# A change to a kernel

A Trainium2 kernel in raw Bass. Each change is traced through the code before it is run; then its result is given, and at the end why.

## The inputs

From the reference program:

~~~python
kernel_name = 'mk_gnn_ffn_d2_gnn_r8_6d3f58'
~~~

The reference program's inputs, by name, type and shape:

~~~text
x: float32 [1250, 512]
src: int32 [41250]
dst: int32 [41250]
edge_attr_512: float32 [41250, 512]
L0_gnn_Wm: float32 [512, 512]
L0_gnn_bm: float32 [512]
L0_gnn_Wu: float32 [512, 1024]
L0_gnn_bu: float32 [512]
L0_gnn_gamma: float32 [512]
L0_gnn_beta: float32 [512]
L0_ffn_router_w: float32 [8, 512]
L0_ffn_w1_all: float32 [8, 256, 512]
L0_ffn_b1_all: float32 [8, 256]
L0_ffn_w2_all: float32 [8, 512, 256]
L0_ffn_b2_all: float32 [8, 512]
L1_gnn_eps: float32 []
L1_gnn_W1: float32 [512, 1024]
L1_gnn_b1: float32 [1024]
L1_gnn_g1: float32 [1024]
L1_gnn_be1: float32 [1024]
L1_gnn_W2: float32 [1024, 512]
L1_gnn_b2: float32 [512]
L1_gnn_g2: float32 [512]
L1_gnn_be2: float32 [512]
L1_ffn_gfc1_w: float32 [512, 512]
L1_ffn_gfc1_b: float32 [512]
L1_ffn_gfc2_w: float32 [8, 512]
L1_ffn_gfc2_b: float32 [8]
L1_ffn_W1: float32 [256, 512]
L1_ffn_b1: float32 [256]
L1_ffn_W2: float32 [512, 256]
L1_ffn_b2: float32 [512]
L1_ffn_ln_g: float32 [512]
L1_ffn_ln_b: float32 [512]
L1_ffn_tv_W1: float32 [8, 256, 512]
L1_ffn_tv_b1: float32 [8, 256]
L1_ffn_tv_W2: float32 [8, 512, 256]
L1_ffn_tv_b2: float32 [8, 512]
L1_ffn_tv_ln_g: float32 [8, 512]
L1_ffn_tv_ln_b: float32 [8, 512]
~~~

## The kernel

This version passes the check below. Parts that the changes do not touch are left out, as marked.

~~~python
from contextlib import ExitStack
import concourse.bass as bass
from concourse import mybir
F32 = mybir.dt.float32
F32R = mybir.dt.float32r
F16 = mybir.dt.float16
BF16 = mybir.dt.bfloat16
I32 = mybir.dt.int32
U32 = mybir.dt.uint32
ALU = mybir.AluOpType
ACT = mybir.ActivationFunctionType
AX = mybir.AxisListType.X
P = 128
NODES, D, EDGES = 1250, 512, 41250
TILES, TP = 10, 125
KT = D // P
GROUP = 4
SLOTS = 3
WIN = 20
# ... lines 20 to 22 left out
NPAD = 1280
# ... lines 24 to 27 left out
HOT = 32
SIDE = 13
TO_INT = 12582912.0
EXPERTS, FF = 8, 256
# ... lines 32 to 34 left out
COLS = [(0, 417), (417, 417), (834, 416)]
NC3 = len(COLS)
ADDED_LAST = 2
SPANS = [(0, 500), (500, 500), (1000, 250)]
# ... lines 39 to 47 stand in the diff
NVEC = _at
def psum_jobs():
    jobs = [("joint_w", k) for k in range(KT)] + [("joint_b",)]
    jobs += [("deg", q) for q in range(3)]
    jobs += [("agg_in", 0, c, f) for c in range(NC3) for f in range(2)]
    jobs += [("deg_T",)]
    jobs += [("agg_in", 1, c, f) for c in range(NC3) for f in range(2)]
# ... lines 55 to 67 stand in the diff
    jobs += [("up", h, c) for h in range(8) for c in range(NC3)]
    jobs += [("down", o, c) for o in range(KT) for c in range(NC3)]
    jobs += [("gin_T", t) for t in range(BANKS)] + h3_jobs()
    jobs += [("gates",)] + [("rows", r) for r in range(3)] + [("b1m",)]
# ... lines 72 to 74 left out
def h3_jobs():
    jobs = []
    hidden = [("gate_hidden", o, c) for c in range(NC3) for o in range(KT)]
# ... lines 78 to 84 left out
def norm_calls():
    calls = [("h0", t) for t in range(TILES)]
    for t in range(TILES):
        calls += [("update", t), ("x1", t)]
# ... lines 89 to 95 stand in the diff
        def sb(name, shape, dt=F32):
            return ctx.enter_context(nc.sbuf_tensor(name, shape, dt))
        def sem(name):
            return ctx.enter_context(nc.semaphore(name))
        XR = sb("X", [P, TILES * D])
        H = sb("H", [TP, TILES, D])
        HT = sb("HT", [P, KT, NODES])
# ... lines 103 to 105 left out
        U = sb("U", [P, 8 * NODES])
        W = sb("W", [P, 8192])
        rows = sb("rows", [TP, 3, D])
        with nc.sbuf_tensor("hi", [P, GROUP, D], F32R) as hi, nc.sbuf_tensor("lo", [P, GROUP, D], F32R) as lo:
            pass
        spare = sb("spare", [P, 2 * GROUP * D])
        ident = sb("ident", [P, P])
        vec = sb("vec", [P, NVEC])
# ... lines 114 to 117 left out
        def view(region, at, parts, *shape):
            n = 1
            for s in shape:
                n *= s
            v = region[0:parts, at:at + n]
            if len(shape) == 2:
                return v.rearrange("p (a b) -> p a b", a=shape[0])
            return v
        X = view(XR, 0, TP, TILES, D)
        ZT = view(U, 0, P, KT, NPAD)
        UP = KT * NPAD
# ... lines 129 to 152 left out
        covers = view(U, 7768, BATCHES, BATCHES)
        joint_w = view(U, UP, P, KT, D)
        joint_b = view(W, 0, TP, D)
# ... lines 156 to 174 stand in the diff
        eyeps = view(U, UP + 4700, TP, TP)
        w_msg = view(W, 0, P, KT, D)
# ... lines 177 to 184 stand in the diff
        gfc1 = view(late, 8192, P, KT, D)
        ffn_w1 = view(late, 10240, P, KT * FF)
        ffn_w2 = view(late, 11264, P, 2 * D)
# ... lines 188 to 195 left out
        psum = [ctx.enter_context(nc.psum_tensor(f"psum{b}", [P, 512], F32)) for b in range(BANKS)]
# ... lines 197 to 206 left out
        zeros = sb("zeros", [P, D], BF16)
# ... lines 208 to 220 left out
        pair_b1 = small[:, 74:78]
# ... lines 222 to 228 left out
        def Q(t):
            return job_number[t]
        idx_in, x_in, vec_in, wmsg_in, wupd_in, rows_in = (sem(n) for n in (
            "idx_in", "x_in", "vec_in", "wmsg_in", "wupd_in", "rows_in"))
        consts = sem("consts")
# ... lines 234 to 241 left out
        keys_ready = [sem(f"keys_ready{s}") for s in range(SLOTS)]
        hot_ready = [sem(f"hot_ready{s}") for s in range(SLOTS)]
        sums_full = [sem(f"sums_full{s}") for s in range(SLOTS)]
        sums_copied = [sem(f"sums_copied{s}") for s in range(SLOTS)]
        sums_T = [sem(f"sums_T{s}") for s in range(SLOTS)]
        counts_full = [sem(f"counts_full{s}") for s in range(SLOTS)]
        flushed = [sem(f"flushed{s}") for s in range(SLOTS)]
        bank_full = [sem(f"bank_full{b}") for b in range(BANKS)]
        bank_free = [sem(f"bank_free{b}") for b in range(BANKS)]
# ... lines 251 to 260 stand in the diff
        h1_ready, pair_b1_set = sem("h1_ready"), sem("pair_b1_set")
        logits_in, exp_done, gate_ready = sem("logits_in"), sem("exp_done"), sem("gate_ready")
        xh_done, bias_done = sem("xh_done"), sem("bias_done")
        over_ready = sem("over_ready")
        split_hi, split_lo, split_used = sem("split_hi"), sem("split_lo"), sem("split_used")
        h2_ready, h3_ready = sem("h2_ready"), sem("h3_ready")
        up_norm, up_done = sem("up_norm"), sem("up_done")
        down_norm, down_done = sem("down_norm"), sem("down_done")
        gsum_done, ghm_ready, g_ready = sem("gsum_done"), sem("ghm_ready"), sem("g_ready")
# ... lines 270 to 273 left out
        class Place:
            def __init__(self, eng, with_base=False):
                self.eng = eng
                self.batch, self.step, self.steps, self.more = (
                    eng.alloc_register(n) for n in ("batch", "step", "steps", "more"))
                eng.reg_mov(self.batch, 0)
                eng.reg_mov(self.step, 0)
                self.load()
            def at(self):
                return self.eng.snap(self.batch, min_val=0, max_val=ROWS_IN - 1)
            def load(self):
                self.eng.reg_load(self.steps, rng[0:1, bass.ds(self.at(), 1)])
            def advance(self):
                eng = self.eng
                eng.reg_add(self.step, self.step, 1)
                eng.reg_sub(self.more, self.steps, self.step)
                eng.reg_alu(self.more, self.more, 1, ALU.min)
                eng.reg_mul(self.step, self.step, self.more)
                eng.reg_add(self.batch, self.batch, 1)
                eng.reg_sub(self.batch, self.batch, self.more)
                self.load()
        def rounds(eng):
            eng.wait_ge(rng_ready, 1)
            return eng.value_load(rng[0:1, TABLE:TABLE + 1], min_val=BATCHES // SLOTS, max_val=VISITS_MAX)
        def wait_converted(eng, s):
# ... lines 299 to 304 stand in the diff
        def emptied(eng, job):
            n = Q(job)
            eng.wait_ge(bank_free[n % BANKS], n // BANKS + 1)
        def spans_under(c, w, spans):
            return [q for q, (c0, w0) in enumerate(spans) if c0 < c + w and c < c0 + w0]
        def bank(job):
            return psum[Q(job) % BANKS]
        def frees(ins, job):
            ins.then_inc(bank_free[Q(job) % BANKS], 1)
# ... lines 314 to 322 left out
        def _(sp):
# ... lines 324 to 357 left out
            with sp.If(many > 0):
                sp.dma_start(counts, late[0:TP, :]).then_inc(counts_stored, 16)
                sp.wait_ge(counts_stored, 16)
            sp.sem_inc(counts_safe, 1)
            with sp.If(many > 0):
                for s in range(TILES):
                    wait_converted(sp, s)
                sp.dma_start(late[0:TP, :], counts).then_inc(counts_restored, 16)
                sp.wait_ge(counts_restored, 16)
# ... lines 367 to 388 stand in the diff
            sp.dma_start(ffn_w1, a["ffn_w1"]).then_inc(landed["tv_w1"], 16)
            sp.dma_start(ffn_w2, a["ffn_w2"]).then_inc(landed["tv_w1"], 16)
            full(sp, ("down", KT - 1, NC3 - 1))
            sp.dma_start(tv_rows, a["tv_rows"]).then_inc(landed["ffn_small"], 16)
            sp.dma_start(gfc2, a["gfc2"]).then_inc(landed["ffn_small"], 16)
            sp.dma_start(gfc2_b, a["gfc2_b"]).then_inc(landed["ffn_small"], 16)
            sp.dma_start(tv_w2, a["tv_w2"]).then_inc(landed["tv_w2"], 16)
# ... lines 396 to 403 left out
        def _(pl):
# ... lines 405 to 407 left out
            pl.affine_select(out=ident[:, :], in_=ident[:, :], compare_op=ALU.not_equal, fill=1.0, base=0,
                             pattern=[[-1, P]], channel_multiplier=1).then_inc(consts, 1)
            pl.iota(step_base, pattern=[[WIN, STEPS]], base=0, channel_multiplier=0,
                    allow_small_or_imprecise_dtypes=True).then_inc(consts, 1)
            pl.iota(iota_src, pattern=[[1, TP]], base=0, channel_multiplier=0,
                    allow_small_or_imprecise_dtypes=True).then_inc(consts, 1)
            pl.iota(iota_key, pattern=[[QSTEP, TILES], [1, WIN]], base=0, channel_multiplier=0,
                    allow_small_or_imprecise_dtypes=True).then_inc(consts, 1)
            pl.iota(iota_dst, pattern=[[1, HOT]], base=0, channel_multiplier=0,
# ... lines 417 to 422 stand in the diff
            pl.wait_ge(vec_in, 32)
            pl.tensor_scalar(eps1, eps_in, 1.0, None, ALU.add).then_inc(pool, 1)
            def inv_std(name, i):
                pl.wait_ge(var_ready, norm_number[name, i] + 1)
# ... lines 427 to 430 left out
                pl.tensor_tensor(o, v, minus_half[0:v.shape[0], :], ALU.pow).then_inc(inv_std_ready, 1)
            def scale_and_shift(name, t):
                inv_std(name, t)
                pl.wait_ge(inv_std_ready, norm_number[name, t] + 1)
                pl.tensor_tensor(ln_nb[:, t:t + 1], ln_nm[:, t:t + 1], ln_rs[:, t:t + 1], ALU.mult).then_inc(shift_ready, 1)
            for t in range(TILES):
                scale_and_shift("h0", t)
            pl.wait_ge(counts_safe, 1)
            for s in range(TILES):
                if CONVERT[s] == "pool":
                    to, ex = in_place(s)
                    pl.tensor_copy(to, ex).then_inc(converted["pool"], 1)
# ... lines 443 to 451 stand in the diff
                pl.wait_ge(h2_ready, t + 1)
                pl.tensor_tensor(X[:, t, :], X[:, t, :], H[:, t, :], ALU.add).then_inc(xh_done, 1)
            for name, n_out in (("up", 8), ("down", KT)):
# ... lines 455 to 472 left out
        def _(ac):
# ... lines 474 to 525 left out
            for t in range(TILES + 2):
                if t < TILES:
                    ac.wait_ge(gelu_in, t + 1)
                    nc.scalar.activation(act_out[t % 2], upd[t % 2], ACT.Gelu).then_inc(gelu_done, 1)
                if t >= 2:
                    job = ("h1_T", t - 2)
# ... lines 532 to 558 stand in the diff
                        normalized(1, t, X[:, t, :], h2_ready)
                if k < TILES:
                    ac.wait_ge(h2_ready, k + 1)
# ... lines 562 to 619 left out
        def _(ve):
# ... lines 621 to 623 left out
            def did(ins):
                steps[0] += 1
                ins.then_inc(dve, 1)
            def settle():
                ve.wait_ge(dve, steps[0])
            def chain(ins):
                did(ins)
                settle()
# ... lines 632 to 769 left out
            for q, (c, w) in enumerate(COLS):
                for f in range(KT):
                    for span in spans_under(c, w, SPANS):
                        emptied(ve, ("agg_in", f // 2, span, f % 2))
# ... lines 774 to 779 stand in the diff
                g = act_out[(t - 1) % 2]
                if 1 <= t <= TILES:
                    ve.wait_ge(gelu_done, t)
                    chain(nc.vector.tensor_tensor(g, g, H[:, t - 1, :], ALU.add))
                    layer_norm_stats(g, t - 1)
                if t >= 2:
                    normalize(H[:, t - 2, :], X[:, t - 2, :], "x1", t - 2).then_inc(h1_ready, 1)
                if t < TILES:
# ... lines 788 to 792 left out
                    nc.vector.tensor_tensor(upd[t % 2], upd[t % 2], rows[:, 0, :], ALU.add).then_inc(gelu_in, 1)
                if 1 <= t <= TILES:
                    x = X[:, t - 1, :]
                    chain(normalize(g, g, "update", t - 1))
                    chain(nc.vector.tensor_tensor(g, g, rows[:, 1, :], ALU.mult))
# ... lines 798 to 846 stand in the diff
            for k in range(TILES - 1, 2 * TILES):
                split_half(1, k)
            for name, arr, n_out, normed, off, gv, bv in (("up", UT, 8, up_norm, 0, "g1", "be1"),
# ... lines 850 to 920 left out
        def _(pe):
# ... lines 922 to 924 left out
            def take(job, loops=0):
                n = Q(job)
                if n >= BANKS:
                    pe.wait_ge(bank_free[n % BANKS], loops + n // BANKS)
                return psum[n % BANKS]
            def fills(ins, job):
                ins.then_inc(bank_full[Q(job) % BANKS], 1)
            def product(job, out_ap, pairs, loops=0):
                take(job, loops)
                for i, (l, r) in enumerate(pairs):
                    mm = nc.tensor.matmul(out_ap, l, r, start=(i == 0), stop=(i == len(pairs) - 1))
                fills(mm, job)
# ... lines 937 to 1031 left out
            for r in range(2):
                counts_product("agg_in", 0, r)
                for q, (c, w) in enumerate(SPANS):
                    for f in range(2):
                        job = ("agg_in", r, q, f)
                        fills(nc.tensor.matmul(bank(job)[:, 0:1], zeros[:, 0:P], zeros[:, 0:1], start=False, stop=True,
                                               skip_group_check=True), job)
                if r == 0:
# ... lines 1040 to 1043 left out
                    for t in range(TILES):
                        mm = nc.tensor.matmul(b[0:TP, t:t + 1], degB[0:1, t * TP:(t + 1) * TP], ones[0:1, 0:1], start=True, stop=True)
                    fills(mm, job)
            for i in range(KT):
                emptied(pe, ("joint_w", i))
            emptied(pe, ("joint_b",))
            def transposed(job, t):
                b = take(job)
# ... lines 1052 to 1063 stand in the diff
                    pe.wait_ge(mean_ready, KT * (spans_under(t * TP, TP, COLS)[-1] + 1))
# ... lines 1065 to 1100 stand in the diff
                for i in range(min(4, TILES - 4 * q)):
                    mm = nc.tensor.transpose(b[0:EXPERTS, i * TP:(i + 1) * TP], gate[:, 4 * q + i, :], ident[0:TP, 0:TP])
                fills(mm, job)
            pe.wait_ge(landed["moe_b2"], 16)
            for q in range(3):
                emptied(pe, ("gate_T", q))
# ... lines 1107 to 1116 stand in the diff
                        for i in range(w // TP):
                            t = c // TP + i
                            mm = nc.tensor.matmul(bank(job)[:, i * TP:(i + 1) * TP], H[:, t, (2 * r + f) * P:(2 * r + f + 1) * P],
                                                  eyeps, start=False, stop=(i == w // TP - 1), skip_group_check=True)
                        fills(mm, job)
            pe.wait_ge(landed["w1"], 16)
# ... lines 1123 to 1134 left out
            for ks in (range(7), range(7, 8)):
                pe.wait_ge(up_done, ks[-1] + 1)
                for job in early:
                    _, o, q = job
# ... lines 1139 to 1213 left out
def kernel(**inputs):
# ... lines 1215 to 1218 left out
    def kxm(w):
        return np.ascontiguousarray(w.reshape(-1, P, w.shape[1]).transpose(1, 0, 2))
# ... lines 1221 to 1223 left out
    def cols(v):
        return v.reshape(-1, P).T
    f = {
        "x": g["x"],
        "edges": np.ascontiguousarray(np.concatenate([by_partition(g["dst"], g["dst"][-1]), by_partition(g["src"], SRC_PAD)], axis=1)),
        "edge_attr": np.concatenate([g["edge_attr_512"], np.zeros((ROWS_IN * GROUP * P - EDGES, D), np.float32)]),
# ... lines 1230 to 1240 stand in the diff
        "gfc1": kxm(g["L1_ffn_gfc1_w"].T), "gfc2": kxm(g["L1_ffn_gfc2_w"].T),
        "gfc2_b": g["L1_ffn_gfc2_b"].reshape(1, EXPERTS),
        "ffn_w1": kxm(g["L1_ffn_W1"].T).reshape(P, -1), "ffn_w2": kxm(g["L1_ffn_W2"].T).reshape(P, -1),
# ... lines 1244 to 1247 left out
    }
    nc = bacc.Bacc("TRN2", target_bir_lowering=False, num_devices=1)
    aps = {n: nc.dram_tensor(f"in_{n}", v.shape, mybir.dt.from_np(v.dtype), kind="ExternalInput").ap()
# ... lines 1251 to 1256 stand in the diff
~~~

## The check

Each version is built for the chip and then run in the instruction-level simulator with its race detector on. The run must end, and the outputs must be finite and agree with the reference within bounds. A version can fail by a data race, a semaphore race, a deadlock, NaN or inf, wrong values, a read of memory that it has not written, or a refusal by the build. The simulator fills memory that was never written with NaN and refuses most reads of bytes that still belong to an earlier tile.

## Change 1, to the kernel above

~~~diff
--- before.py
+++ after.py
@@ -39,9 +39,16 @@
 F32R_SAFE = 2048
 CONVERT = ("act", "dve", "act", "dve", "act", "dve", "act", "pool", "pool", "pool")
 BANKS = 8
+CHUNK = 384
+SUB = CHUNK // P
+EXPERT_ROWS = -(-NODES // CHUNK) * CHUNK
+SLOT_ROWS = (EXPERTS + 1) * EXPERT_ROWS
+CHUNKS_MAX = EXPERTS + (2 * NODES - EXPERTS) // CHUNK
+W1_COLS = KT * FF + 2
+FIRST_ROUTED = 7
 VEC = {}
 _at = 0
-for _name, _n in [("bm", 4), ("moe_b1", 16), ("b1", 8), ("g1", 8), ("be1", 8), ("b2", 4), ("g2", 4),
+for _name, _n in [("bm", 4), ("b1", 8), ("g1", 8), ("be1", 8), ("b2", 4), ("g2", 4),
                   ("be2", 4), ("gfc1_b", 4)]:
     VEC[_name] = (_at, _at + _n)
     _at += _n
@@ -55,13 +62,13 @@
     for t in range(TILES + 2):
         if t < TILES:
             jobs.append(("update", t))
+        if t == TILES - 1:
+            jobs.append(("router", 0))
         if t == TILES:
-            jobs.append(("router",))
+            jobs.append(("rank",))
         if t >= 2:
             jobs.append(("h1_T", t - 2))
-    for e in range(EXPERTS):
-        jobs += [("moe_hidden", e, m, c) for m in range(2) for c in range(NC3)]
-        jobs += [("moe_out", e, t) for t in range(TILES)]
+    jobs.append(("router", 1))
     jobs += [("gate_T", q) for q in range(3)]
     jobs += [("moe_bias", t) for t in range(TILES)]
     jobs += [("gin", r, c, f) for r in range(2) for c in range(NC3) for f in range(2)]
@@ -89,7 +96,7 @@
     calls += [("x2", t) for t in range(TILES)] + [("up", h) for h in range(8)] + [("down", h) for h in range(KT)]
     calls += [("x3", t) for t in range(TILES)] + [("y", t) for t in range(TILES)]
     return {call: n for n, call in enumerate(calls)}
-def gnn_ffn_kernel(nc, a, out, counts):
+def gnn_ffn_kernel(nc, a, out, counts, slots_in, slots_out):
     job_number = psum_jobs()
     norm_number = norm_calls()
     with ExitStack() as ctx:
@@ -156,19 +163,28 @@
         bmB = view(W, 7424, P, KT, P)
         degB = view(W, 6144, P, NODES)
         recB = view(XR, 0, P, NODES)
-        hidden = [view(U, s * 2 * NODES, P, 2, NODES) for s in range(2)]
-        gateT = view(U, 0, EXPERTS, NODES)
-        gate = view(U, UP + 2100, TP, TILES, EXPERTS)
-        probs = view(U, UP + 2200, TP, TILES, EXPERTS)
-        top_v = view(U, UP + 2300, TP, TILES, EXPERTS)
-        top_i = U[0:TP, UP + 2400:UP + 2480].bitcast(U32).rearrange("p (t e) -> p t e", t=TILES)
-        top_f = view(U, UP + 2500, TP, TILES, EXPERTS)
-        pick = view(U, UP + 2600, TP, TILES, EXPERTS)
-        pick2 = view(U, UP + 2700, TP, TILES, EXPERTS)
+        def route(at, *shape):
+            return view(W, 7396 + at, TP, *shape)
+        gateT = view(W, 2048, EXPERTS, NODES)
+        top_v = route(0, TILES, EXPERTS)
+        top_i = W[0:TP, 7396 + 80:7396 + 160].bitcast(U32).rearrange("p (t e) -> p t e", t=TILES)
+        top_f = route(160, TILES, 2)
+        pick = [route(180 + 80 * k, TILES, EXPERTS) for k in range(2)]
+        routed = W[0:TP, 7396 + 340:7396 + 380].bitcast(BF16).rearrange("p (t e) -> p t e", t=TILES)
+        ranked = [route(380 + 80 * k, TILES, EXPERTS) for k in range(2)]
+        rank_of = [route(540 + 10 * k, TILES) for k in range(2)]
+        place_of = [W[0:TP, 7396 + 560 + 10 * k:7396 + 570 + 10 * k].bitcast(I32) for k in range(2)]
+        gate = route(580, TILES, EXPERTS)
+        rtmp, rsum = route(660, TILES), route(670, TILES)
+        rw = route(680, 2, TILES)
+        chunk_hit = view(W, 7396 + 700, 1, EXPERTS, 4)
+        chunk_n = view(W, 7396 + 732, 1, EXPERTS)
+        rounds_f = view(W, 7396 + 740, 1, 1)
+        chunk_steps = view(W, 7396 + 744, TP, 4)
+        tri = sb("tri", [TP, TP], BF16)
+        ones_b = sb("ones_b", [TP, TP], BF16)
+        moe_n = sb("moe_n", [1, EXPERTS + 12], I32)
         iota8 = sb("iota8", [TP, EXPERTS])
-        rtmp = view(U, UP + 2810, TP, TILES)
-        rsum = view(U, UP + 2820, TP, TILES)
-        rw = view(U, UP + 2840, TP, 2, TILES)
         moe_b2 = view(U, UP + 4100, EXPERTS, D)
         router_w = sb("router_w", [P, KT, EXPERTS])
         UT = view(U, 0, P, 8, NODES)
@@ -177,8 +193,14 @@
         w_upd = view(W, 2048, P, 8, D)
         upd = [view(U, UP + 2048 + s * D, TP, D) for s in range(2)]
         act_out = [view(U, UP + 2048 + (2 + s) * D, TP, D) for s in range(2)]
-        moe_w1 = [view(U, UP + s * 1024, P, KT, FF) for s in range(2)]
+        moe_w1 = [U[:, UP:UP + W1_COLS], W[:, 4096:4096 + W1_COLS]]
         moe_w2 = [view(W, s * 1024, P, 2, D) for s in range(2)]
+        tok = [view(spare, s * SUB * D, P, SUB, D) for s in range(2)]
+        HTf = HT[:, :, :].rearrange("p k n -> p (k n)")
+        tokT = [view(HTf, s * KT * CHUNK, P, KT, CHUNK) for s in range(2)]
+        hidden = [view(U, s * 2 * CHUNK, P, 2, CHUNK) for s in range(2)]
+        moe_o = [view(U, 1536 + s * SUB * D, P, SUB, D) for s in range(2)]
+        back = [[view(U, t * D, TP, D), view(HTf, t * D, TP, D) if t < TILES - 1 else view(U, UP, TP, D)] for t in range(TILES)]
         w1 = view(W, 4096, P, KT, HID)
         w2 = view(W, 0, P, 8, D)
         tv_w1 = view(late, 0, P, EXPERTS, KT * FF)
@@ -251,10 +273,23 @@
         landed = {n: sem(f"{n}_landed") for n in (
             "router_w", "moe_b2", "w1", "w2", "tv_w1", "tv_w2", "ffn_small")}
         moe_in = [sem(f"moe_weights_landed{s}") for s in range(2)]
+        cleared, scattered, placed, picked = sem("slots_cleared"), sem("scattered"), sem("placed"), sem("picked")
+        chunks_ready = sem("chunks_ready")
+        tok_in = [sem(f"tok_landed{s}") for s in range(2)]
+        tok_T = [sem(f"tok_T{s}") for s in range(2)]
+        tokT_copied = [sem(f"tokT_copied{s}") for s in range(2)]
+        hid_full = [sem(f"hid_full{s}") for s in range(2)]
+        hid_ready = [sem(f"hid_ready{s}") for s in range(2)]
+        moe_full = [sem(f"moe_full{b}") for b in range(2)]
+        moe_copied = [sem(f"moe_copied{b}") for b in range(2)]
+        moe_stored = [sem(f"moe_stored{s}") for s in range(2)]
+        moe_landed, moe_drained = sem("moe_landed"), sem("moe_drained")
+        gathered = [sem(f"gathered{t}") for t in range(TILES)]
         cover_ready, cover_full = sem("cover_ready"), sem("cover_full")
         counts_done, counts_safe, counts_stored, counts_restored = (sem(n) for n in (
             "counts_done", "counts_safe", "counts_stored", "counts_restored"))
         converted = {n: sem(f"converted_by_{n}") for n in ("act", "dve", "pool")}
+        rank_full = sem("rank_full")
         var_ready, inv_std_ready = sem("var_ready"), sem("inv_std_ready")
         mean_ready, bmB_ready = sem("mean_ready"), sem("bmB_ready")
         gelu_in, gelu_done = sem("gelu_in"), sem("gelu_done")
@@ -299,6 +334,39 @@
             eng.wait_ge(converted[CONVERT[s]], CONVERT[0:s + 1].count(CONVERT[s]))
         def in_place(s):
             return AT3[:, s, 0:NODES], ATX[:, s, 0:NODES]
+        class Chunk:
+            def __init__(self, eng, name):
+                self.eng = eng
+                self.expert, self.part, self.parts, self.more = (
+                    eng.alloc_register(f"{name}_{n}") for n in ("expert", "part", "parts", "more"))
+                eng.reg_mov(self.expert, 0)
+                eng.reg_mov(self.part, 0)
+                self.load()
+            def load(self):
+                at = self.eng.snap(self.expert, min_val=0, max_val=EXPERTS + 8)
+                self.eng.reg_load(self.parts, moe_n[0:1, bass.ds(at, 1)])
+            def rows(self):
+                eng = self.eng
+                eng.reg_alu(self.more, self.expert, EXPERTS, ALU.min)
+                eng.reg_mul(self.more, self.more, EXPERT_ROWS // CHUNK)
+                eng.reg_add(self.more, self.more, self.part)
+                return eng.snap(eng.snap(self.more, min_val=0, max_val=SLOT_ROWS // CHUNK - 1) * CHUNK)
+            def weights(self):
+                eng = self.eng
+                eng.reg_alu(self.more, self.expert, EXPERTS - 1, ALU.min)
+                return eng.snap(self.more, min_val=0, max_val=EXPERTS - 1)
+            def advance(self):
+                eng = self.eng
+                eng.reg_add(self.part, self.part, 1)
+                eng.reg_sub(self.more, self.parts, self.part)
+                eng.reg_alu(self.more, self.more, 1, ALU.min)
+                eng.reg_mul(self.part, self.part, self.more)
+                eng.reg_add(self.expert, self.expert, 1)
+                eng.reg_sub(self.expert, self.expert, self.more)
+                self.load()
+        def chunk_rounds(eng):
+            eng.wait_ge(chunks_ready, 1)
+            return eng.value_load(moe_n[0:1, EXPERTS + 11:EXPERTS + 12], min_val=EXPERTS // 2, max_val=CHUNKS_MAX // 2)
         def full(eng, job, loops=0):
             n = Q(job)
             eng.wait_ge(bank_full[n % BANKS], loops + (n // BANKS + 1))
@@ -367,22 +435,49 @@
             sp.wait_ge(mean_ready, NC3 * KT)
             for t in range(TILES):
                 sp.dma_start(X[:, t, :], a["x"][t * TP:(t + 1) * TP, :]).then_inc(x_in, 16)
+            sp.dma_start(slots_in.rearrange("(p r) (h d) -> p (r h) d", p=P, h=2), zeros[:, :].bitcast(F32).unsqueeze(1)
+                         .broadcast_to([P, 2 * SLOT_ROWS // P, D // 2])).then_inc(cleared, 16)
             sp.wait_ge(gelu_in, TILES)
+            sp.dma_start(moe_b2, a["moe_b2"]).then_inc(landed["moe_b2"], 16)
+            def load_weights(s, chunk):
+                e = chunk.weights()
+                sp.dma_start(moe_w1[s], a["moe_w1"][bass.ds(e, 1), :, :].rearrange("e p n -> p (e n)")).then_inc(moe_in[s], 16)
+                sp.dma_start(moe_w2[s], a["moe_w2"][bass.ds(e, 1), :, :, :].rearrange("e p k f -> p (e k) f")).then_inc(moe_in[s], 16)
+            def load_tokens(s, chunk):
+                sp.dma_start(tok[s], slots_in[bass.ds(chunk.rows(), CHUNK), :].rearrange("(p r) d -> p r d", p=P))\
+                  .then_inc(tok_in[s], 16)
+            n_rounds = chunk_rounds(sp)
+            ahead, done = Chunk(sp, "ahead"), Chunk(sp, "done")
             for s in range(2):
-                sp.dma_start(moe_w1[s], a["moe_w1"][s]).then_inc(moe_in[s], 16)
-                sp.dma_start(moe_w2[s], a["moe_w2"][s]).then_inc(moe_in[s], 16)
+                sp.sem_inc(moe_stored[s], 16)
+            load_weights(0, ahead)
+            sp.wait_ge(scattered, 16 * 2 * TILES)
+            load_tokens(0, ahead)
+            ahead.advance()
+            load_tokens(1, ahead)
+            load_weights(1, ahead)
+            ahead.advance()
+            with sp.Fori(0, n_rounds) as i:
+                for s in range(2):
+                    sp.wait_ge(tok_T[s], i * KT + KT)
+                    load_tokens(s, ahead)
+                    sp.wait_ge(moe_full[s], i * 3 + (2 + s))
+                    load_weights(s, ahead)
+                    ahead.advance()
+                    for b in range(2):
+                        sp.wait_ge(moe_copied[b], i * 3 + (3 - b + s * (1 + b)))
+                    sp.dma_start(slots_out[bass.ds(done.rows(), CHUNK), :].rearrange("(p r) d -> p r d", p=P), moe_o[s])\
+                      .then_inc(moe_stored[s], 16)
+                    done.advance()
+            for s in range(2):
+                sp.wait_ge(moe_stored[s], n_rounds * 16 + 16)
+                sp.wait_ge(tok_in[s], n_rounds * 16 + 16)
+                sp.wait_ge(moe_in[s], n_rounds * 32 + 32)
+            sp.wait_ge(moe_drained, 1)
+            sp.sem_inc(moe_landed, 1)
+            sp.wait_ge(h2_ready, TILES)
             sp.dma_start(w1, a["w1"]).then_inc(landed["w1"], 16)
-            sp.dma_start(moe_b2, a["moe_b2"]).then_inc(landed["moe_b2"], 16)
-            with sp.Fori(0, EXPERTS // 2 - 1) as pair:
-                for s in range(2):
-                    full(sp, ("moe_out", s, TILES - 1), loops=pair * 4)
-                    sp.dma_start(moe_w1[s], a["moe_w1"][bass.ds(pair * 2 + (2 + s), 1), :, :, :].rearrange("e p k f -> p (e k) f"))\
-                      .then_inc(moe_in[s], 16)
-                    sp.dma_start(moe_w2[s], a["moe_w2"][bass.ds(pair * 2 + (2 + s), 1), :, :, :].rearrange("e p k f -> p (e k) f"))\
-                      .then_inc(moe_in[s], 16)
-            full(sp, ("moe_out", EXPERTS - 1, TILES - 1))
             sp.dma_start(w2, a["w2"]).then_inc(landed["w2"], 16)
-            full(sp, ("moe_bias", TILES - 1))
             full(sp, ("gin", 1, NC3 - 1, 1))
             sp.dma_start(gfc1, a["gfc1"]).then_inc(landed["tv_w1"], 16)
             sp.dma_start(tv_w1, a["tv_w1"]).then_inc(landed["tv_w1"], 16)
@@ -417,6 +512,12 @@
                     allow_small_or_imprecise_dtypes=True).then_inc(consts, 1)
             pl.iota(iota8[:, :], pattern=[[1, EXPERTS]], base=0, channel_multiplier=0,
                     allow_small_or_imprecise_dtypes=True).then_inc(consts, 1)
+            pl.memset(tri[:, :], 1.0).then_inc(pool, 1)
+            pl.memset(ones_b[:, :], 1.0).then_inc(pool, 1)
+            pl.memset(moe_n[:, :], 1).then_inc(pool, 1)
+            pl.wait_ge(pool, 5)
+            pl.affine_select(out=tri[:, :], in_=tri[:, :], compare_op=ALU.is_gt, fill=0.0, base=0,
+                             pattern=[[1, TP]], channel_multiplier=-1).then_inc(consts, 1)
             pl.memset(U[:, 0:KT * NPAD], 0.0).then_inc(zeroed, 1)
             for s in range(4):
                 pl.memset(ATX[:, s, :], 0.0).then_inc(zeroed, 1)
@@ -443,9 +544,23 @@
             for t in range(TILES):
                 inv_std("update", t)
                 inv_std("x1", t)
+            pl.iota(chunk_steps, pattern=[[CHUNK, 4]], base=0, channel_multiplier=0,
+                    allow_small_or_imprecise_dtypes=True).then_inc(consts, 1)
+            pl.wait_ge(cleared, 16)
+            for g, ts in enumerate((range(FIRST_ROUTED), range(FIRST_ROUTED, TILES))):
+                pl.wait_ge(placed, g + 1)
+                for t in ts:
+                    for k in range(2):
+                        pl.indirect_dma_start(slots_in[:, :], bass.IndirectOffsetOnAxis(ap=place_of[k][:, t:t + 1], axis=0),
+                                              H[:, t, :], None).then_inc(scattered, 16)
             full(pl, ("update", TILES - 1))
-            pl.wait_ge(pool, 3)
+            pl.wait_ge(pool, 6)
             pl.tensor_scalar(eyeps, ident[0:TP, 0:TP], eps1, None, ALU.mult).then_inc(pool, 1)
+            pl.wait_ge(moe_landed, 1)
+            for t in range(TILES):
+                for k in range(2):
+                    pl.indirect_dma_start(back[t][k], None, slots_out[:, :],
+                                          bass.IndirectOffsetOnAxis(ap=place_of[k][:, t:t + 1], axis=0)).then_inc(gathered[t], 16)
             for t in range(TILES):
                 scale_and_shift("x2", t)
             for t in range(TILES):
@@ -532,27 +647,22 @@
                     full(ac, job)
                     frees(nc.scalar.activation(tile(HT, t - 2), bank(job)[:, 0:KT * TP].rearrange("p (k n) -> p k n", k=KT),
                                                ACT.Copy), job)
-            emptied(ac, ("router",))
-            nc.scalar.activation(probs, probs, ACT.Exp).then_inc(exp_done, 1)
-            with ac.Fori(0, EXPERTS // 2) as pair:
-                n = Q(("moe_hidden", 1, 1, NC3 - 1))
-                ac.wait_ge(bank_free[n % BANKS], pair * 4 + (n // BANKS - 3))
-                nc.scalar.activation(pair_b1, vec[:, bass.ds(pair * 4 + VEC["moe_b1"][0], 4)], ACT.Copy)\
-                    .then_inc(pair_b1_set, 1)
-                ac.wait_ge(pair_b1_set, pair + 1)
-                for s in range(2):
-                    for m in range(2):
-                        for q, (c, w) in enumerate(COLS):
-                            job = ("moe_hidden", s, m, q)
-                            full(ac, job, loops=pair * 4)
-                            frees(nc.scalar.activation(
-                                hidden[s][:, m, c:c + w], bank(job)[:, 0:w], ACT.Relu,
-                                bias=pair_b1[:, 2 * s + m:2 * s + m + 1]), job)
+            ac.wait_ge(logits_in, 1)
+            nc.scalar.activation(top_v, top_v, ACT.Exp).then_inc(exp_done, 1)
             for q in range(3):
                 w = min(4, TILES - 4 * q) * TP
                 job = ("gate_T", q)
                 full(ac, job)
                 frees(nc.scalar.activation(gateT[:, q * 500:q * 500 + w], bank(job)[0:EXPERTS, 0:w], ACT.Copy), job)
+            n_rounds = chunk_rounds(ac)
+            for s in range(2):
+                ac.sem_inc(hid_ready[s], 1)
+            with ac.Fori(0, n_rounds) as i:
+                for s in range(2):
+                    for m in range(2):
+                        ac.wait_ge(hid_full[s], i * 2 + (m + 1))
+                        nc.scalar.activation(hidden[s][:, m, :], psum[4 + m][:, 0:CHUNK], ACT.Relu,
+                                             bias=moe_w1[s][:, KT * FF + m:KT * FF + m + 1]).then_inc(hid_ready[s], 1)
             for k in range(TILES + 5):
                 for t in (0, 1) if k == 0 else (k + 1,):
                     if t < TILES:
@@ -774,6 +884,47 @@
                     nc.vector.tensor_tensor(ZT[:, f, c:c + w], ZT[:, f, c:c + w], recB[:, c:c + w], ALU.mult)\
                       .then_inc(mean_ready, 1)
             emptied(ve, ("joint_b",))
+            def choose(g, ts):
+                job = ("router", g)
+                full(ve, job)
+                logits = bank(job)[0:TP, 0:len(ts) * EXPERTS].rearrange("p (t e) -> p t e", t=len(ts))
+                for t in ts:
+                    did(nc.vector.max(top_v[:, t, :], logits[:, t - ts[0], :]))
+                settle()
+                for t in ts:
+                    ins = nc.vector.max_index(top_i[:, t, :], top_v[:, t, :], logits[:, t - ts[0], :])
+                    if t == ts[-1]:
+                        frees(ins, job)
+                    else:
+                        did(ins)
+                emptied(ve, job)
+                settle()
+                these = slice(ts[0], ts[-1] + 1)
+                e8 = iota8[:, :].unsqueeze(1).broadcast_to([TP, len(ts), EXPERTS])
+                chain(nc.vector.tensor_copy(top_f[:, these, :], top_i[:, these, 0:2]))
+                for k in range(2):
+                    did(nc.vector.tensor_tensor(pick[k][:, these, :], e8, top_f[:, these, k].unsqueeze(2).broadcast_to([TP, len(ts), EXPERTS]),
+                                                ALU.is_equal))
+                settle()
+                nc.vector.tensor_tensor(routed[:, these, :], pick[0][:, these, :], pick[1][:, these, :], ALU.add).then_inc(picked, 1)
+            def place(g, ts):
+                these = slice(ts[0], ts[-1] + 1)
+                ve.wait_ge(rank_full, g + 1)
+                ranks = bank(("rank",))[0:TP, ts[0] * EXPERTS:(ts[-1] + 1) * EXPERTS].rearrange("p (t e) -> p t e", t=len(ts))
+                for k in range(2):
+                    did(nc.vector.tensor_tensor(ranked[k][:, these, :], pick[k][:, these, :], ranks, ALU.mult))
+                settle()
+                for k in range(2):
+                    did(nc.vector.tensor_reduce(rank_of[k][:, these], ranked[k][:, these, :], AX, ALU.add))
+                settle()
+                for k in range(2):
+                    ins = nc.vector.scalar_tensor_tensor(out=place_of[k][:, these], in0=top_f[:, these, k], scalar=float(EXPERT_ROWS),
+                                                         in1=rank_of[k][:, these], op0=ALU.mult, op1=ALU.add)
+                    if k == 0:
+                        did(ins)
+                    else:
+                        ins.then_inc(placed, 1)
+            groups = (range(FIRST_ROUTED), range(FIRST_ROUTED, TILES))
             ve.wait_ge(rows_in, 48)
             ve.wait_ge(x_in, 32 * TILES)
             for t in range(TILES + 2):
@@ -798,49 +949,71 @@
                     chain(nc.vector.tensor_tensor(g, g, rows[:, 2, :], ALU.add))
                     chain(nc.vector.tensor_tensor(x, x, g, ALU.add))
                     layer_norm_stats(x, t - 1)
-            full(ve, ("router",))
-            logits = bank(("router",))[0:TP, 0:TILES * EXPERTS].rearrange("p (t e) -> p t e", t=TILES)
+                if t == TILES - 1:
+                    choose(0, groups[0])
+                if t == TILES:
+                    place(0, groups[0])
+            choose(1, groups[1])
+            place(1, groups[1])
             def per_node(v):
                 return v.unsqueeze(2).broadcast_to([TP, TILES, EXPERTS])
-            chain(nc.vector.tensor_reduce(rtmp, logits, AX, ALU.max))
-            frees(nc.vector.tensor_tensor(probs, logits, per_node(rtmp), ALU.subtract), ("router",))
+            totals = bank(("rank",))[0:1, TILES * EXPERTS:(TILES + 1) * EXPERTS]
+            ve.wait_ge(consts, 8)
+            chain(nc.vector.tensor_tensor(chunk_hit, chunk_steps[0:1, :].unsqueeze(1).broadcast_to([1, EXPERTS, 4]),
+                                          totals.unsqueeze(2).broadcast_to([1, EXPERTS, 4]), ALU.is_lt))
+            chain(nc.vector.tensor_reduce(chunk_n, chunk_hit, AX, ALU.add))
+            chain(nc.vector.tensor_scalar(chunk_n, chunk_n, 1.0, None, ALU.max))
+            did(nc.vector.tensor_copy(moe_n[:, 0:EXPERTS], chunk_n))
+            chain(nc.vector.tensor_reduce(rounds_f, chunk_n, AX, ALU.add))
+            chain(nc.vector.tensor_scalar(rounds_f, rounds_f, 0.5, 0.25, ALU.mult, ALU.add))
+            chain(nc.vector.tensor_scalar(rounds_f, rounds_f, TO_INT, TO_INT, ALU.add, ALU.subtract))
+            nc.vector.tensor_copy(moe_n[:, EXPERTS + 11:EXPERTS + 12], rounds_f).then_inc(chunks_ready, 1)
+            did(nc.vector.tensor_copy(rtmp, top_v[:, :, 0]))
+            settle()
+            nc.vector.tensor_tensor(top_v, top_v, per_node(rtmp), ALU.subtract).then_inc(logits_in, 1)
             ve.wait_ge(exp_done, 1)
-            chain(nc.vector.tensor_reduce(rsum, probs, AX, ALU.add))
-            chain(nc.vector.reciprocal(rsum, rsum))
-            chain(nc.vector.tensor_tensor(probs, probs, per_node(rsum), ALU.mult))
-            for t in range(TILES):
-                did(nc.vector.max(top_v[:, t, :], probs[:, t, :]))
-            settle()
-            for t in range(TILES):
-                did(nc.vector.max_index(top_i[:, t, :], top_v[:, t, :], probs[:, t, :]))
-            did(nc.vector.tensor_tensor(rtmp, top_v[:, :, 0], top_v[:, :, 1], ALU.add))
-            settle()
-            did(nc.vector.tensor_copy(top_f, top_i))
-            chain(nc.vector.tensor_scalar(rtmp, rtmp, 1e-9, None, ALU.add))
+            did(nc.vector.tensor_reduce(rsum, top_v, AX, ALU.add))
+            chain(nc.vector.tensor_tensor(rtmp, top_v[:, :, 0], top_v[:, :, 1], ALU.add))
+            chain(nc.vector.scalar_tensor_tensor(out=rtmp, in0=rsum, scalar=1e-9, in1=rtmp, op0=ALU.mult, op1=ALU.add))
             chain(nc.vector.reciprocal(rtmp, rtmp))
             for k in range(2):
                 did(nc.vector.tensor_tensor(rw[:, k, :], top_v[:, :, k], rtmp, ALU.mult))
-            e8 = iota8[:, :].unsqueeze(1).broadcast_to([TP, TILES, EXPERTS])
-            did(nc.vector.tensor_tensor(pick, e8, per_node(top_f[:, :, 0]), ALU.is_equal))
-            chain(nc.vector.tensor_tensor(pick2, e8, per_node(top_f[:, :, 1]), ALU.is_equal))
-            did(nc.vector.tensor_tensor(pick, pick, per_node(rw[:, 0, :]), ALU.mult))
-            chain(nc.vector.tensor_tensor(pick2, pick2, per_node(rw[:, 1, :]), ALU.mult))
-            nc.vector.tensor_tensor(gate, pick, pick2, ALU.add).then_inc(gate_ready, 1)
-            ve.wait_ge(gate_ready, 1)
-            with ve.Fori(0, EXPERTS // 2) as pair:
+            settle()
+            for k in range(2):
+                did(nc.vector.tensor_tensor(pick[k], pick[k], per_node(rw[:, k, :]), ALU.mult))
+            settle()
+            nc.vector.tensor_tensor(gate, pick[0], pick[1], ALU.add).then_inc(gate_ready, 1)
+            for t in range(TILES):
+                job = ("moe_bias", t)
+                full(ve, job)
+                frees(nc.vector.tensor_tensor(X[:, t, :], bank(job)[0:TP, :], X[:, t, :], ALU.add), job)
+            n_rounds = chunk_rounds(ve)
+            def copy_tokens(s, i):
+                for f in range(KT):
+                    ve.wait_ge(tok_T[s], i * KT + (f + 1))
+                    nc.vector.tensor_copy(tokT[s][:, f, :], psum[f][:, 0:CHUNK]).then_inc(tokT_copied[s], 1)
+            for b in range(2):
+                ve.sem_inc(moe_copied[b], 1)
+            copy_tokens(0, 0)
+            with ve.Fori(0, n_rounds) as i:
                 for s in range(2):
-                    for t in range(TILES):
-                        job = ("moe_out", s, t)
-                        full(ve, job, loops=pair * 4)
-                        frees(nc.vector.scalar_tensor_tensor(
-                            out=X[:, t, :], in0=bank(job)[0:TP, :], scalar=gate[:, t, bass.ds(pair * 2 + s, 1)],
-                            in1=X[:, t, :], op0=ALU.mult, op1=ALU.add), job)
+                    copy_tokens(1 - s, i + s)
+                    for r in range(SUB):
+                        b = (SUB * s + r) % 2
+                        ve.wait_ge(moe_full[b], i * 3 + ((SUB * s + r) // 2 + 1))
+                        if r == 0:
+                            ve.wait_ge(moe_stored[s], i * 16 + 16)
+                        nc.vector.tensor_copy(moe_o[s][:, r, :], psum[6 + b][:, :]).then_inc(moe_copied[b], 1)
+            for b in range(2):
+                ve.wait_ge(moe_copied[b], n_rounds * 3 + 1)
+            ve.wait_ge(tokT_copied[0], n_rounds * KT + KT)
+            ve.sem_inc(moe_drained, 1)
             for t in range(TILES + 1):
                 if t < TILES:
-                    job = ("moe_bias", t)
-                    full(ve, job)
-                    frees(nc.vector.tensor_tensor(X[:, t, :], bank(job)[0:TP, :], X[:, t, :], ALU.add), job)
-                    emptied(ve, job)
+                    ve.wait_ge(gathered[t], 32)
+                    for k in range(2):
+                        chain(nc.vector.scalar_tensor_tensor(out=X[:, t, :], in0=back[t][k], scalar=rw[:, k, t:t + 1], in1=X[:, t, :],
+                                                             op0=ALU.mult, op1=ALU.add))
                     layer_norm_stats(X[:, t, :], t, negated=True)
                 if t >= 2:
                     split_half(1, t - 2)
@@ -1052,12 +1225,33 @@
                 for f in range(KT):
                     mm = nc.tensor.transpose(b[:, f * TP:(f + 1) * TP], H[:, t, f * P:(f + 1) * P], ident[0:TP, 0:TP])
                 fills(mm, job)
-            def route(t):
-                emptied(pe, ("h1_T", t))
-                for k in range(KT):
-                    mm = nc.tensor.matmul(bank(("router",))[0:TP, t * EXPERTS:(t + 1) * EXPERTS],
-                                          HT[:, k, t * TP:(t + 1) * TP], router_w[:, k, :], start=(k == 0), stop=(k == KT - 1))
-                return mm
+            def route(g, ts):
+                job = ("router", g)
+                take(job)
+                for t in ts:
+                    emptied(pe, ("h1_T", t))
+                    for k in range(KT):
+                        mm = nc.tensor.matmul(bank(job)[0:TP, (t - ts[0]) * EXPERTS:(t - ts[0] + 1) * EXPERTS],
+                                              HT[:, k, t * TP:(t + 1) * TP], router_w[:, k, :], start=(k == 0), stop=(k == KT - 1))
+                fills(mm, job)
+            def rank(g, ts):
+                b = bank(("rank",))
+                pe.wait_ge(picked, g + 1)
+                if g == 0:
+                    take(("rank",))
+                    nc.tensor.matmul(b[0:TP, 0:(TILES + 1) * EXPERTS], zeros[0:TP, 0:TP], zeros[0:TP, 0:(TILES + 1) * EXPERTS],
+                                     start=True, stop=False, skip_group_check=True)
+                else:
+                    pe.wait_ge(placed, g)
+                for t in ts:
+                    nc.tensor.matmul(b[0:TP, t * EXPERTS:(t + 1) * EXPERTS], tri[:, :], routed[:, t, :], start=False, stop=False,
+                                     skip_group_check=True)
+                    mm = nc.tensor.matmul(b[0:TP, (t + 1) * EXPERTS:(TILES + 1) * EXPERTS].rearrange("p (t e) -> p t e", e=EXPERTS),
+                                          ones_b[:, :], routed[:, t:t + 1, :].broadcast_to([TP, TILES - t, EXPERTS]),
+                                          start=False, stop=(t == TILES - 1), skip_group_check=True)
+                mm.then_inc(rank_full, 1)
+            groups = (range(FIRST_ROUTED), range(FIRST_ROUTED, TILES))
+            pe.wait_ge(consts, 7)
             for t in range(TILES + 2):
                 if t < TILES:
                     job = ("update", t)
@@ -1065,36 +1259,17 @@
                     product(job, bank(job)[0:TP, :],
                             [(src[:, k, t * TP:(t + 1) * TP], w[:, k, :])
                              for src, w in ((HT, w_upd), (ZT, joint_w)) for k in range(KT)])
+                if t == TILES - 1:
+                    pe.wait_ge(landed["router_w"], 16)
+                    route(0, groups[0])
                 if t == TILES:
-                    pe.wait_ge(landed["router_w"], 16)
-                    take(("router",))
-                    for i in range(TILES - 3):
-                        route(i)
+                    rank(0, groups[0])
                 if t >= 2:
                     pe.wait_ge(h1_ready, t - 1)
                     transposed(("h1_T", t - 2), t - 2)
-                if t == TILES:
-                    route(TILES - 3)
-            route(TILES - 2)
-            fills(route(TILES - 1), ("router",))
-            with pe.Fori(0, EXPERTS // 2) as pair:
-                for s in range(2):
-                    pe.wait_ge(moe_in[s], pair * 32 + 32)
-                    for m in range(2):
-                        for q, (c, w) in enumerate(COLS):
-                            job = ("moe_hidden", s, m, q)
-                            product(job, bank(job)[:, 0:w],
-                                    [(moe_w1[s][:, k, m * P:(m + 1) * P], HT[:, k, c:c + w]) for k in range(KT)],
-                                    loops=pair * 4)
-                    for t in range(TILES):
-                        job = ("moe_out", s, t)
-                        for q in spans_under(t * TP, TP, COLS):
-                            for m in range(2):
-                                n = Q(("moe_hidden", s, m, q))
-                                pe.wait_ge(bank_free[n % BANKS], pair * 4 + (n // BANKS + 1))
-                        product(job, bank(job)[0:TP, :],
-                                [(hidden[s][:, k, t * TP:(t + 1) * TP], moe_w2[s][:, k, :]) for k in range(2)],
-                                loops=pair * 4)
+            route(1, groups[1])
+            rank(1, groups[1])
+            pe.wait_ge(gate_ready, 1)
             for q in range(3):
                 job = ("gate_T", q)
                 b = take(job)
@@ -1107,10 +1282,46 @@
             for t in range(TILES):
                 job = ("moe_bias", t)
                 product(job, bank(job)[0:TP, :], [(gateT[:, t * TP:(t + 1) * TP], moe_b2)])
+            n_rounds = chunk_rounds(pe)
+            for t in range(TILES):
+                emptied(pe, ("moe_bias", t))
+            def turn(s, i):
+                pe.wait_ge(tok_in[s], i * 16 + 16)
+                for f in range(KT):
+                    if not (isinstance(i, int) and i == 0 and s == 0):
+                        pe.wait_ge(tokT_copied[1 - s], (i + (s - 1)) * KT + (f + 1))
+                    for r in range(SUB):
+                        mm = nc.tensor.transpose(psum[f][:, r * P:(r + 1) * P], tok[s][:, r, f * P:(f + 1) * P], ident[:, :])
+                    mm.then_inc(tok_T[s], 1)
+            def hide(s, i):
+                pe.wait_ge(moe_in[s], i * 32 + 32)
+                pe.wait_ge(tokT_copied[s], i * KT + KT)
+                for m in range(2):
+                    pe.wait_ge(hid_ready[1 - s], (i + s) * 2 + 1)
+                    for k in range(KT):
+                        mm = nc.tensor.matmul(psum[4 + m][:, 0:CHUNK], moe_w1[s][:, k * FF + m * P:k * FF + (m + 1) * P],
+                                              tokT[s][:, k, :], start=(k == 0), stop=(k == KT - 1))
+                    mm.then_inc(hid_full[s], 1)
+            def project(s, i):
+                pe.wait_ge(hid_ready[s], i * 2 + 3)
+                for r in range(SUB):
+                    n = SUB * s + r
+                    pe.wait_ge(moe_copied[n % 2], i * 3 + (n // 2 + 1))
+                    for m in range(2):
+                        mm = nc.tensor.matmul(psum[6 + n % 2][:, :], hidden[s][:, m, r * P:(r + 1) * P], moe_w2[s][:, m, :],
+                                              start=(m == 0), stop=(m == 1))
+                    mm.then_inc(moe_full[n % 2], 1)
+            turn(0, 0)
+            with pe.Fori(0, n_rounds) as i:
+                for s in range(2):
+                    hide(s, i)
+                    turn(1 - s, i + s)
+                    project(s, i)
+            pe.wait_ge(moe_drained, 1)
             for r in range(2):
                 counts_product("gin", 1, r)
                 pe.wait_ge(h2_ready, TILES)
-                pe.wait_ge(pool, 4)
+                pe.wait_ge(pool, 7)
                 for q, (c, w) in enumerate(SPANS):
                     for f in range(2):
                         job = ("gin", r, q, f)
@@ -1230,11 +1441,12 @@
         "w_msg": kxm(g["L0_gnn_Wm"]), "w_upd": kxm(g["L0_gnn_Wu"].T),
         "rows": np.stack([g["L0_gnn_bu"], g["L0_gnn_gamma"], g["L0_gnn_beta"]]),
         "vec": np.ascontiguousarray(np.concatenate([cols(g[n]) for n in (
-            "L0_gnn_bm", "L0_ffn_b1_all", "L1_gnn_b1", "L1_gnn_g1", "L1_gnn_be1", "L1_gnn_b2", "L1_gnn_g2",
+            "L0_gnn_bm", "L1_gnn_b1", "L1_gnn_g1", "L1_gnn_be1", "L1_gnn_b2", "L1_gnn_g2",
             "L1_gnn_be2", "L1_ffn_gfc1_b")], axis=1)),
         "eps": g["L1_gnn_eps"].reshape(1, 1),
         "router_w": kxm(g["L0_ffn_router_w"].T),
-        "moe_w1": np.stack([kxm(w.T) for w in g["L0_ffn_w1_all"]]),
+        "moe_w1": np.stack([np.concatenate([kxm(w.T).reshape(P, -1), cols(b)], axis=1)
+                            for w, b in zip(g["L0_ffn_w1_all"], g["L0_ffn_b1_all"])]),
         "moe_w2": np.stack([kxm(w.T) for w in g["L0_ffn_w2_all"]]),
         "moe_b2": g["L0_ffn_b2_all"],
         "w1": kxm(g["L1_gnn_W1"]), "w2": kxm(g["L1_gnn_W2"]),
@@ -1251,6 +1463,7 @@
            for n, v in f.items()}
     out = nc.dram_tensor("out", (NODES, D), F32, kind="ExternalOutput").ap()
     counts = nc.dram_tensor("counts", (TP, TILES * NPAD), F32, kind="Internal").ap()
-    gnn_ffn_kernel(nc, aps, out, counts)
+    slots_in, slots_out = (nc.dram_tensor(n, (SLOT_ROWS, D), F32, kind="Internal").ap() for n in ("slots_in", "slots_out"))
+    gnn_ffn_kernel(nc, aps, out, counts, slots_in, slots_out)
     r = run_bass_kernel_spmd(nc, [{f"in_{n}": v for n, v in f.items()}], core_ids=[0])
     return r.results[0]["out"]
~~~

### Trace

1. Hunks in order.
- Constants: CHUNK 384, SUB 3, EXPERT_ROWS 1536, SLOT_ROWS 13824, CHUNKS_MAX 14. `moe_b1` leaves `vec`.
- `psum_jobs`: `("router",)` becomes `("router", 0)` and `("router", 1)`. `("rank",)` is new. All `moe_hidden` and `moe_out` jobs go.
- Views: the routing tables move to W 7396 onward and `gateT` to W 2048. `moe_w1`, `tok`, `tokT`, `hidden`, `moe_o` and `back` are new or moved. `tri`, `ones_b` and `moe_n` are new.
- Semaphores: the slot, token, hidden, moe and gather ones, plus `rank_full`.
- `Chunk` and `chunk_rounds`: register walks over `moe_n`.
- SP: clears `slots_in`, loads tokens and weights, stores `slots_out`, and loads `w1` later.
- Pool: `tri`, `chunk_steps`, the scatters and gathers; its `pool` counts grow by 3.
- ACT: Exp on `top_v`, `gate_T` before the expert loop, Relu from psum 4 and 5.
- DVE: `choose`, `place`, the chunk counts, the bias, the copies, the combine.
- PE: `route`, `rank`, `turn`, `hide`, `project`.
- Host: biases appended to `moe_w1`; two DRAM tensors.

2. Constant semaphore counts. `consts` receives ident 1, step_base 2, iota_src 3, iota_key 4, iota_dst 5, iota8 6, tri 7, chunk_steps 8. PE waits 7 before `tri`, and DVE waits 8 before `chunk_steps`. For `pool`, the old wait of 3 covered eps1, so 2 came before it. Now 2 + 3 = 5, then eps1 makes 6 and eyeps 7. The waits of 5, 6 and 7 agree.

3. Is the rank arithmetic right? `affine_select` keeps 1 where f - p > 0, so `tri[p, f]` is 1 for p < f and the product counts earlier partitions. The `ones_b` product adds tile t to columns (t+1)*8 up to 88, which is TILES - t tiles, the same as its broadcast. The zero matmul with `start=True` covers columns 0 to 87 and sets their bits, and later ones use `start=False`, so they accumulate. The Trainium skill's PSUM page states this rule for `first_mm`. Values are sound.

4. Does the PE write the rank bank while DVE reads it? Group 1 passes `pe.wait_ge(placed, g)` with g = 1, which comes from the last instruction of `place(0)`. DVE reads group 1 only after `rank_full` reaches 2. That pair is ordered.

5. Chunk counts. An expert of n rows gives the number of {0, 384, 768, 1152} below n, that is ceil(n/384), at least 1. The total is at most 8 + 2492//384 = 14. Rounds are x*0.5 + 0.25 rounded: 8 gives 4, 13 gives 6.75, so 7. These lie inside the load bounds 4 and 7. `ahead` passes at most three dummy steps, so its expert index reaches 11, where `moe_n` was set to 1. Rows stop at 8*4 = 32, below 35. At most one dummy chunk is stored. In bounds.

6. Router phase, first trips. At t = 9 PE fills `("router", 0)` after `h1_T` 0 to 6 are emptied. ACT empties `h1_T` 6 in its iteration 8. DVE runs `choose(0)` at the end of its iteration 9. At t = 10 PE waits `picked` 1, runs `rank(0)`, then needs `h1_ready` 9, which DVE gives in iteration 10 before `place(0)`. No cycle there.

7. The job ring next. Each job n takes bank n % 8, and the waits are `bank_free[n % BANKS], loops + n // BANKS` in `take` and `loops + (n // BANKS + 1)` on `bank_full` in `full`. The scheme holds only if every earlier job of that bank increments both semaphores once. Numbers: joint 0 to 4, deg 5 to 7, agg_in 0 is 8 to 13, deg_T 14, agg_in 1 is 15 to 20. Then update 0 is 21 and update 1 is 22. Pairs follow from t = 2 (update 23, h1_T 24) to t = 8 (35, 36). Update 9 is 37, router 0 is 38, h1_T 7 is 39, rank is 40, h1_T 8 is 41, h1_T 9 is 42, router 1 is 43, gate_T is 44 to 46, moe_bias is 47 to 56.

8. Who fills and frees job 40, on bank 0? `rank` ends with `mm.then_inc(rank_full, 1)`, not `fills`. The readers are `ranked` through `did`, and `chunk_hit` through `chain`. Both increment `dve`, and `k == 1` of `place` increments `placed`. `frees` is called for the router jobs, for gate_T, for moe_bias and for h1_T. No printed line names `("rank",)` in `fills` or `frees`. The name is new with this change, so lines left out as untouched cannot hold it.

9. Could another increment cover the gap? The old `("router",)` job had one `fills` and one `frees`. In the new one `choose` frees each router job once, on its last tile's `max_index`. The expert loop uses `psum[...]` directly with its own semaphores and gives `bank_free` nothing; it also comes later. The sem_inc calls touch only `moe_stored`, `hid_ready`, `moe_copied`, `moe_drained`, `moe_landed`. Nothing compensates.

10. Consequence by hand. The next job on bank 0 is 48, `("moe_bias", 1)`. `product` calls `take`, which waits `bank_free[0] >= 6`. Increments available come from jobs 0, 8, 16, 24 and 32, five in all. Number 40 gives none. PE stops after moe_bias 0. DVE then waits `bank_full[0] >= 7` for the same job, with six due at most, and cannot go on. Even with another base number, rank + 8 is moe_bias 1: h1_T 8, h1_T 9, router 1, three gate_T, moe_bias 0, moe_bias 1. So the stall does not rest on the count before update 0.

11. Are those two waits reached? `gate_ready` comes after `exp_done`, ACT waits `logits_in`, and DVE gives it after `chunks_ready`. gate_T 44 to 46 are on banks 4 to 6, whose earlier jobs are freed. moe_bias 0 is on bank 7, last used by h1_T 7 (39), which ACT frees. All reachable, so PE arrives at job 48.

12. Remaining places, briefly. `zeros` viewed as F32 gives [128, 256], broadcast to 216, and 108*2 = 216 matches. In the loop, moe bank 0 has three fills per round (n = 0, 2, 4) and bank 1 three (1, 3, 5), matching `i * 3`. `moe_copied` starts at 1, and SP's waits for s = 0 are 3 and 2, for s = 1 are 4 and 4, which fit. `w1` overlaps `rw` in W but waits `h2_ready` TILES, after the combine. The scatters into `slots_in` go to distinct rows; how the detector sees their extents is not shown.

13. Weighing. The missing fill and free of job 40 stop PE at moe_bias 1 on every schedule, before the expert loop and gathers. The indirect scatters come sooner and carry only a possible detector objection. The forecast is a hang.

Verdict before the run: it deadlocks (chance of passing: 5 in 100).

### Result

The version deadlocked.

~~~text
DeadlockException: Deadlock detected!
simulate(): machine quiescent with 50 timeline(s) still parked — deadlock:
  core 0 I-10294: parked on SemWait { wait: SyncWait { sync_type: semaphore, id: 174, ant_name: Some("tok_T0"), wait_mode: sem_ge_reg, wait_value: None, wait_reg: Some("SP_tmp_1212") }, receive_overhead_ns: 0 }
  core 0 I-1586: parked on SemWait { wait: SyncWait { sync_type: semaphore, id: 188, ant_name: Some("moe_landed"), wait_mode: sem_ge_imm, wait_value: Some(1), wait_reg: None }, receive_overhead_ns: 8 }
  core 0 I-2178: parked on SemWait { wait: SyncWait { sync_type: semaphore, id: 178, ant_name: Some("hid_full0"), wait_mode: sem_ge_reg, wait_value: None, wait_reg: Some("Activation_tmp_2175") }, receive_overhead_ns: 8 }
  core 0 I-6167: parked on SemWait { wait: SyncWait { sync_type: semaphore, id: 142, ant_name: Some("bank_full0"), wait_mode: sem_ge_imm, wait_value: Some(7), wait_reg: None }, receive_overhead_ns: 7 }
[cut]
~~~

## Trying a fix

Steps 8 and 10 found this: job 40, `("rank",)`, never fills or frees bank 0. I-6167 parks on `bank_full0` for 7, as DVE does for `moe_bias` 1. The `moe_landed`, `tok_T0` and `hid_full0` waits are downstream; the message is cut.

~~~diff
--- before.py
+++ after.py
@@ -910,5 +910,8 @@
             def place(g, ts):
                 these = slice(ts[0], ts[-1] + 1)
-                ve.wait_ge(rank_full, g + 1)
+                if g == 0:
+                    ve.wait_ge(rank_full, 1)
+                else:
+                    full(ve, ("rank",))
                 ranks = bank(("rank",))[0:TP, ts[0] * EXPERTS:(ts[-1] + 1) * EXPERTS].rearrange("p (t e) -> p t e", t=len(ts))
                 for k in range(2):
@@ -960,6 +963,7 @@
             totals = bank(("rank",))[0:1, TILES * EXPERTS:(TILES + 1) * EXPERTS]
             ve.wait_ge(consts, 8)
-            chain(nc.vector.tensor_tensor(chunk_hit, chunk_steps[0:1, :].unsqueeze(1).broadcast_to([1, EXPERTS, 4]),
-                                          totals.unsqueeze(2).broadcast_to([1, EXPERTS, 4]), ALU.is_lt))
+            frees(nc.vector.tensor_tensor(chunk_hit, chunk_steps[0:1, :].unsqueeze(1).broadcast_to([1, EXPERTS, 4]),
+                                          totals.unsqueeze(2).broadcast_to([1, EXPERTS, 4]), ALU.is_lt), ("rank",))
+            emptied(ve, ("rank",))
             chain(nc.vector.tensor_reduce(chunk_n, chunk_hit, AX, ALU.add))
             chain(nc.vector.tensor_scalar(chunk_n, chunk_n, 1.0, None, ALU.max))
@@ -1250,5 +1254,8 @@
                                           ones_b[:, :], routed[:, t:t + 1, :].broadcast_to([TP, TILES - t, EXPERTS]),
                                           start=False, stop=(t == TILES - 1), skip_group_check=True)
-                mm.then_inc(rank_full, 1)
+                if g == 0:
+                    mm.then_inc(rank_full, 1)
+                else:
+                    fills(mm, ("rank",))
             groups = (range(FIRST_ROUTED), range(FIRST_ROUTED, TILES))
             pe.wait_ge(consts, 7)
~~~

Job 40 now adds its one fill at the last rank matmul and its one free at `chunk_hit`, the last reader of the bank. Bank 0 then reaches 6 free and, after `moe_bias` 1, 7 full. `emptied(ve, ("rank",))` replaces the settling that `chain` gave. No space is added. The remaining risk is a fault in the expert loop, the gathers or the later phases, which the stopped run never completed. Chance of passing: 82 in 100.

The patched version passed the check.

The run confirms that one fill and one free for job 40 clear the deadlock and that the expert loop, gathers and later phases pass the check; the patched version was not run on a chip. The patch cures the fault. It gives up no part of the change, and `emptied` makes DVE wait where `chain` already did. The three hunks were tested only together.

## Why change 1 failed

The rule is the kernel's own arithmetic: `take` and `full` derive their thresholds from a job's number, so each listed job with a later job on its bank owes that bank one fill and one free; a bank's last job owes only the increments that some wait counts. Before the change the single `("router",)` job paid both, through `fills` and `frees`. A private semaphore such as `rank_full` orders the data but pays neither. A chip would hang as well, because no instruction supplies the missing increments (not run).

The trace in hindsight. The forecast was right. Steps 7, 8 and 10 decided it, and they hold.

Step 9's list after "The sem_inc calls touch only" covers the calls that the change adds, but not all the printed code: SP also has `sp.sem_inc(counts_safe, 1)`. That one does not touch the bank counts either, so the finding stands.

Step 2's two `pool` increments before eps1 are inferred from the old wait of 3, since those lines are left out; the patched version's run ends with the waits of 5, 6 and 7 in place. The doubt about the scatters in step 12 is settled for the check, which the patched version passed with the scatters unchanged. The first run stopped SP and ACT at the first waits of their expert loops, so only the run of the patched version tested that loop's work.

To carry over. When a job is added to a list whose position fixes bank and semaphore thresholds, check that it makes every increment that later thresholds count, even if it has a private semaphore of its own. Here that is one fill at its last write and one free at its last read.
